# Filler matmuls on the tensor engine through the start-up phase, with the threshold sums moved to the other job bank

A Trainium2 kernel in raw Bass, reviewed for correctness before it was run.

## The reference

~~~python
import numpy as np
import jax
import jax.numpy as jnp
def _softmax(x, axis=-1):
    return jax.nn.softmax(x, axis=axis)
def _gelu(x):
    return jax.nn.gelu(x, approximate=True)
def _silu(x):
    return jax.nn.silu(x)
def _sigmoid(x):
    return jax.nn.sigmoid(x)
def _layernorm(x, axis=-1, eps=1e-05):
    m = jnp.mean(x, axis=axis, keepdims=True)
    v = jnp.var(x, axis=axis, keepdims=True)
    return (x - m) / jnp.sqrt(v + eps)
def _scatter_add(tgt, idx, src, axis=0):
    return tgt.at[idx].add(src)
def _segment_sum(src, seg, n):
    return jax.ops.segment_sum(src, seg, n)
kernel_name = 'mk_seq_postln_d1_jaxref_r4_2717a1'
def setup_inputs(seed: int=0):
    np.random.seed(seed)
    _w = jnp.asarray
    def _L0_attn_setup():
        import jax, jax.numpy as jnp
        import numpy as np
        HIDDEN = 256
        HEADS = 16
        HEAD_DIM = HIDDEN // HEADS
        ROPE_BASE = 10000.0
        def _rope_cos_sin(seq_len, dim):
            inv_freq = 1.0 / ROPE_BASE ** (jnp.arange(0, dim, 2, dtype=jnp.float32) / dim)
            t = jnp.arange(seq_len, dtype=jnp.float32)
            freqs = jnp.einsum('i,j->ij', t, inv_freq)
            emb = jnp.concatenate([freqs, freqs], axis=-1)
            return (jnp.cos(emb), jnp.sin(emb))
        def _apply_rope(x, cos, sin):
            x1, x2 = (x[..., 0::2], x[..., 1::2])
            c = cos[..., :x1.shape[-1]]
            s = sin[..., :x1.shape[-1]]
            return jnp.concatenate([x1 * c - x2 * s, x1 * s + x2 * c], axis=-1)
        key = jax.random.key(seed)
        ks = jax.random.split(key, 9)
        B, S = (4, 512)
        lim = 1.0 / np.sqrt(HIDDEN)
        def lin(kw, kb):
            W = jax.random.uniform(kw, (HIDDEN, HIDDEN), jnp.float32, -lim, lim)
            b = jax.random.uniform(kb, (HIDDEN,), jnp.float32, -lim, lim)
            return (W, b)
        Wq, bq = lin(ks[0], ks[1])
        Wk, bk = lin(ks[2], ks[3])
        Wv, bv = lin(ks[4], ks[5])
        Wo, bo = lin(ks[6], ks[7])
        x = jax.random.normal(ks[8], (B, S, HIDDEN), jnp.float32)
        return {'x': x, 'Wq': Wq, 'bq': bq, 'Wk': Wk, 'bk': bk, 'Wv': Wv, 'bv': bv, 'Wo': Wo, 'bo': bo}
    _L0_attn_in = _L0_attn_setup()
    def _L0_ffn_setup():
        import jax, jax.numpy as jnp
        import numpy as np
        EPS = 1e-05
        def _quantize(W):
            gamma = jnp.mean(jnp.abs(W))
            return jnp.clip(jnp.round(W / (gamma + EPS)), -1.0, 1.0)
        key = jax.random.key(seed)
        k_x, k_w1, k_b1, k_w2, k_b2 = jax.random.split(key, 5)
        n_embd = 256
        d_ff = 4 * n_embd
        B, S = (4, 1024)
        bound1 = 1.0 / np.sqrt(n_embd)
        bound2 = 1.0 / np.sqrt(d_ff)
        x = jax.random.normal(k_x, (B, S, n_embd), dtype=jnp.float32)
        W1 = jax.random.uniform(k_w1, (d_ff, n_embd), jnp.float32, -bound1, bound1)
        b1 = jax.random.uniform(k_b1, (d_ff,), jnp.float32, -bound1, bound1)
        W2 = jax.random.uniform(k_w2, (n_embd, d_ff), jnp.float32, -bound2, bound2)
        b2 = jax.random.uniform(k_b2, (n_embd,), jnp.float32, -bound2, bound2)
        return {'x': x, 'W1': W1, 'b1': b1, 'W2': W2, 'b2': b2}
    _L0_ffn_in = _L0_ffn_setup()
    _d = {'L0_attn_x': _L0_attn_in['x'], 'L0_attn_Wq': _L0_attn_in['Wq'], 'L0_attn_bq': _L0_attn_in['bq'], 'L0_attn_Wk': _L0_attn_in['Wk'], 'L0_attn_bk': _L0_attn_in['bk'], 'L0_attn_Wv': _L0_attn_in['Wv'], 'L0_attn_bv': _L0_attn_in['bv'], 'L0_attn_Wo': _L0_attn_in['Wo'], 'L0_attn_bo': _L0_attn_in['bo'], 'L0_ffn_W1': _L0_ffn_in['W1'], 'L0_ffn_b1': _L0_ffn_in['b1'], 'L0_ffn_W2': _L0_ffn_in['W2'], 'L0_ffn_b2': _L0_ffn_in['b2']}
    _x0 = _d['L0_attn_x']
    _d['L0_attn_x'] = jax.random.normal(jax.random.fold_in(jax.random.key(seed), 1), (16, 1024, 256), dtype=_x0.dtype)
    del _x0
    return _d
def reference(L0_attn_x, L0_attn_Wq, L0_attn_bq, L0_attn_Wk, L0_attn_bk, L0_attn_Wv, L0_attn_bv, L0_attn_Wo, L0_attn_bo, L0_ffn_W1, L0_ffn_b1, L0_ffn_W2, L0_ffn_b2):
    def _L0_attn_ref(x, Wq, bq, Wk, bk, Wv, bv, Wo, bo):
        import jax, jax.numpy as jnp
        import numpy as np
        HIDDEN = 256
        HEADS = 16
        HEAD_DIM = HIDDEN // HEADS
        ROPE_BASE = 10000.0
        def _rope_cos_sin(seq_len, dim):
            inv_freq = 1.0 / ROPE_BASE ** (jnp.arange(0, dim, 2, dtype=jnp.float32) / dim)
            t = jnp.arange(seq_len, dtype=jnp.float32)
            freqs = jnp.einsum('i,j->ij', t, inv_freq)
            emb = jnp.concatenate([freqs, freqs], axis=-1)
            return (jnp.cos(emb), jnp.sin(emb))
        def _apply_rope(x, cos, sin):
            x1, x2 = (x[..., 0::2], x[..., 1::2])
            c = cos[..., :x1.shape[-1]]
            s = sin[..., :x1.shape[-1]]
            return jnp.concatenate([x1 * c - x2 * s, x1 * s + x2 * c], axis=-1)
        B, S, _ = x.shape
        scale = HEAD_DIM ** (-0.5)
        def proj(W, b):
            y = jnp.einsum('bsd,ed->bse', x, W) + b
            return y.reshape(B, S, HEADS, HEAD_DIM).transpose(0, 2, 1, 3)
        q = proj(Wq, bq)
        k = proj(Wk, bk)
        v = proj(Wv, bv)
        cos, sin = _rope_cos_sin(S, HEAD_DIM)
        cos = cos[None, None]
        sin = sin[None, None]
        q = _apply_rope(q, cos, sin) * scale
        k = _apply_rope(k, cos, sin)
        attn = jnp.einsum('bhsd,bhtd->bhst', q, k)
        attn = jax.nn.softmax(attn, axis=-1)
        out = jnp.einsum('bhst,bhtd->bhsd', attn, v)
        out = out.transpose(0, 2, 1, 3).reshape(B, S, HIDDEN)
        return jnp.einsum('bsd,ed->bse', out, Wo) + bo
    def _L0_ffn_ref(x, W1, b1, W2, b2):
        import jax, jax.numpy as jnp
        import numpy as np
        EPS = 1e-05
        def _quantize(W):
            gamma = jnp.mean(jnp.abs(W))
            return jnp.clip(jnp.round(W / (gamma + EPS)), -1.0, 1.0)
        Wq1 = _quantize(W1)
        Wq2 = _quantize(W2)
        h = jax.nn.relu(jnp.einsum('bsd,fd->bsf', x, Wq1) + b1)
        out = jnp.einsum('bsf,df->bsd', h, Wq2) + b2
        return out
    x = L0_attn_x
    x = _layernorm(x + _L0_attn_ref(x, L0_attn_Wq, L0_attn_bq, L0_attn_Wk, L0_attn_bk, L0_attn_Wv, L0_attn_bv, L0_attn_Wo, L0_attn_bo), axis=-1)
    x = _layernorm(x + _L0_ffn_ref(x, L0_ffn_W1, L0_ffn_b1, L0_ffn_W2, L0_ffn_b2), axis=-1)
    return x
_drawn_inputs = setup_inputs
def setup_inputs(seed=0):
    import zlib
    import numpy as np
    out = dict(_drawn_inputs(seed))
    spreads = {}
    factors = {'L0_attn_Wq': 8.0,
     'L0_attn_bq': 8.0,
     'L0_attn_Wk': 8.0,
     'L0_attn_bk': 8.0,
     'L0_attn_Wv': 4.871,
     'L0_ffn_b1': 21.642,
     'L0_ffn_b2': 64.0,
     'L0_attn_bv': 4.683,
     'L0_attn_bo': 2.807}
    for name, (base, spread) in spreads.items():
        noise = np.random.default_rng([zlib.crc32(name.encode()), seed]).standard_normal(out[name].shape)
        drawn = base * np.exp(spread * noise) if base else spread * noise
        out[name] = jnp.asarray(drawn.astype(out[name].dtype))
    for name, factor in factors.items():
        out[name] = (out[name] * factor).astype(out[name].dtype)
    return out
~~~

## The kernel before

This version passed the check below.

Parts that the change does not touch are left out, as marked.

~~~python
import numpy as np
import concourse.bass as bass
from concourse import mybir
from contextlib import ExitStack
B, S, D = 16, 1024, 256
H, HD = 16, 16
F = 1024
P = 128
G = 4
HG = H // G
TQ = S // G
TL = TQ // P
TT = S // P
KC = D // P
FT = F // P
QH = 2
NQ = S // QH
STEPS = QH * TT
VW = HD + 1
PARTS = 2
TERMS = 3
ROWS = TERMS * HD
MROWS = 2
UPPER = P // 2
RING = 3
SC_BANKS = 2
MS_BANKS = 3
HALF = HG // 2
Q_PARTS = [0, 0, 1]
K_PARTS = [0, 1, 0]
EPS = 1e-5
Q_SCALE = HD ** -0.5
NS1 = HG * TT * 2
OWN_STEPS = 4
HALF_TILES = NS1 // QH
IN_WAIT = 12
TERNARY_PIECES = 4
JOBS_BEHIND = ("e0", "o0", "v0", "t3a", "f0", "f2", "g0", "g2")
PROJ_JOBS = {1: [{2: "e0", 3: "e1", 4: "o0", 5: "o1", 6: "v0", 7: "v1"}],
             2: [{0: "e0", 1: "e1", 2: "o0", 3: "o1", 4: "v0", 5: "v1"}, {8: "e0", 9: "e1", 10: "o0", 11: "o1", 12: "v0", 13: "v1"}]}
TAIL_JOBS = {0: "t3a", 1: "t3b", 6: "t4", 8: "f0", 9: "f1", 10: "f2", 11: "f3", 12: "g0", 13: "g1", 14: "g2", 15: "g3"}
SPLIT_STEP = 14
SPARE_WEIGH = 3
SECOND_SPLIT_STEP = 5
RECIP_AT = (10, 3)
FIRST_RECIP_AT = (11, 3)
HEADS_SIDE_BY_SIDE = (0, 2, 1, 3)
LOW_STEPS = {61: 0, 62: 1}
FIRST_NORM = {(1, 1): "sum 0", (1, 2): "sum 1", (1, 3): "stats 0", (3, 2): "stats 1", (3, 3): "moments 0"}
SECOND_SUMS = {(15, 1): "sum 0", (15, 2): "sum 1"}
LAST_PERIOD = 11
LAST_JOBS = {0: "t3a", 1: "t3b", 6: "t4", 7: "f0", 8: "f1", 9: "f2", 10: "f3", 13: "g0", 14: "g1", 15: "g2", 16: "g3"}
LAST_FIRST_NORM = {(1, 1): "sum 0", (1, 2): "sum 1", (2, 1): "stats 0", (2, 3): "stats 1", (3, 0): "moments 0"}
LAST_SECOND_NORM = {(16, 1): "sum 0", (16, 2): "sum 1", (17, 1): "stats 0", (17, 3): "stats 1", (18, 0): "moments 0"}
LAST_RECIP_AT = (3, 3)
LAST_LOW_AT = (6, 2)
SECOND_NORM = {(6, 1): "stats 0", (8, 1): "stats 1", (8, 3): "moments 0"}
NORM_BEFORE_LAST = {(0, 1): "stats 0", (0, 3): "stats 1", (2, 0): "moments 0"}
MAXIMA_AT = {(OWN_STEPS, 0): "combine 1", (OWN_STEPS, 1): "turn 1",
             (OWN_STEPS + TT, 0): "combine 0", (OWN_STEPS + TT, 1): "turn 0"}
def projected(b, g):
    if b == 0 and g < 2:
        return [(1, 2 * g), (1, 2 * g + 1)]
    batch, quarter = (b + 1, g + 2) if g < 2 else (b + 2, g - 2)
    return [] if batch >= B else [(batch, quarter)]
def projected_next(b, g):
    return projected(b + (g + 1) // G, (g + 1) % G)[:1]
def half_at(b, g, qh):
    at = QH * g + qh
    return (at % G, at // G) if b == B - 1 else (g, qh)
def last_tail(k):
    return B - 2 + k // G, k % G
def last_tails_at(step):
    return [(k, step - LAST_PERIOD * k) for k in range(G + 2) if step >= LAST_PERIOD * k]
def last_jobs(step):
    return [("tail", last_tail(k), LAST_JOBS[r]) for k, r in last_tails_at(step) if r in LAST_JOBS]
def jobs_at(b, g, step, tail):
    if b == B - 1:
        return last_jobs(g * STEPS + step)
    found = projected(b, g)
    jobs = [("tail", (b - 1, g), TAIL_JOBS[step])] if tail and step in TAIL_JOBS else []
    return jobs + [("proj", at, table[step]) for at, table in zip(found, PROJ_JOBS.get(len(found), [])) if step in table]
def without_jobs(b, g, st_):
    return (b == 0 or (b == B - 2 and g >= 2) or (b == B - 1 and g == 0)) and not jobs_at(b, g, st_, b > 0)
def behind_last_pair(jobs):
    return len(jobs) == 1 and jobs[0][2] in JOBS_BEHIND
def without_maxima(b, g, st_):
    return (b, g) == (B - 1, G - 1) and st_ >= OWN_STEPS
def head_at(b, g, st_, j):
# ... lines 90 to 101 left out
def in_first_unit():
    begin, at, parts = HALF_TILES + IN_WAIT, HALF_TILES + IN_WAIT, []
    own = 4 * OWN_STEPS
    for n in range(own):
# ... lines 106 to 111 left out
FIRST_TILES = in_first_unit()
FIRST_ORDER = [*range(0, HALF_TILES, 2), *range(1, HALF_TILES, 2)]
# ... lines 114 to 129 left out
def build(nc, x, xt, wqk, bqk, wv, bvc, wo, bo, w1, b1, w2, b2, rope, ident, out):
# ... lines 131 to 133 left out
    ALU = mybir.AluOpType
    ACT = mybir.ActivationFunctionType
    AX = mybir.AxisListType
    qk_d = nc.dram_tensor("qk_parts", (B, 2, D, PARTS, S), fp32).ap()
    v_d = nc.dram_tensor("v_ones", (B, G, P, TT * HG * VW), fp32).ap()
    at_d = nc.dram_tensor("attention", (B, G, P, S), fp32).ap()
    rd_d = nc.dram_tensor("reciprocals", (B, G, H, TQ), fp32).ap()
    m_d = nc.dram_tensor("maxima", (B, G, QH, MROWS, HG * S), fp32).ap()
    with ExitStack() as ctx:
        def sb(name, shape, dt=fp32):
            return ctx.enter_context(nc.sbuf_tensor(name, shape, dt))
        def pb(name, shape):
            return ctx.enter_context(nc.psum_tensor(name, shape, fp32))
        def sem(name):
            return ctx.enter_context(nc.semaphore(name))
        id_sb = sb("id_sb", [P, P])
        ones = sb("ones", [P, P])
        wqk_r = [sb(f"wqk_r{i}", [P, KC, 2, 2, P], fp32r) for i in range(2)]
        bqk_sb = sb("bqk_sb", [P, 2, 2])
# ... lines 153 to 164 left out
        zeros = sb("zeros", [P, HG * TT])
        asum = sb("asum", [P, 2])
        thr = sb("thr", [P, 2, 2])
        xt_sb = sb("xt_sb", [P, KC, TQ])
        xt_r = [sb(f"xt_r{i}", [P, KC, TQ], fp32r) for i in range(2)]
# ... lines 170 to 266 left out
        QK_DMAS = 2 * 2 * TERMS
# ... lines 268 to 325 left out
        def rotate_even(wait, engine, b, g, into=steady_rot):
# ... lines 327 to 329 left out
            wait.wait_ge(s["even_taken"], upto(b, g, 2, 2))
            engine.tensor_tensor(into[0], ev_sb[:, :, :], cos, ALU.mult).then_inc(s["products"], 1)
            engine.tensor_tensor(into[1], ev_sb[:, :, :], sin, ALU.mult).then_inc(s["products"], 1)
        def rotate_odd(wait, engine, b, g):
            tt = engine.tensor_tensor
            cos, sin = table_of(g)
            wait.wait_ge(s["odd_taken"], upto(b, g, 2, 2))
            tt(os_[:, :, :], od_sb[:, :, :], sin, ALU.mult).then_inc(s["products"], 1)
            tt(oc[:, :, :], od_sb[:, :, :], cos, ALU.mult).then_inc(s["products"], 1)
        def add_products(wait, engine, b, g, into=steady_rot, out_=parts):
            tt = engine.tensor_tensor
# ... lines 341 to 349 left out
            tt(into[0], into[0], os_[:, :, :], ALU.subtract).then_inc(s["roped"], 1)
            tt(into[1], into[1], oc[:, :, :], ALU.add).then_inc(s["roped"], 1)
        def split(wait, engine, b, g):
            tt = engine.tensor_tensor
# ... lines 354 to 364 left out
        def _(sp):
# ... lines 366 to 459 left out
            def unit(b, g, tail, first, tail_before):
# ... lines 461 to 486 left out
                for at in proj[-1:]:
                    proj_out(*at)
            def batch(b, tail=True, first=False, tail_before=True):
                for g in range(G):
                    unit(b, g, tail, first, tail_before)
# ... lines 492 to 616 left out
            move_maxima(0, 0, 0)
            sp.wait_ge(s["bias_ready"], 1)
            for piece in range(TERNARY_PIECES):
                columns = slice(piece % 2 * (F // 2), (piece % 2 + 1) * (F // 2))
                sp.dma_start(raw_again[piece], w1[piece // 2 * P:(piece // 2 + 1) * P, columns]).then_inc(s["w1_again"], 16)
            for piece in range(TERNARY_PIECES):
                sp.dma_start(raw_again[TERNARY_PIECES + piece].rearrange("p (c f) -> p c f", c=2),
# ... lines 624 to 633 left out
        def _(pe):
            halves = [0]
            turned = [0]
            begun = {}
            def in_halves(banks, terms, phase, first=True, last=True, tell=None):
                if phase == 1 and first:
                    if tell:
# ... lines 641 to 782 left out
            def turn_denominators():
                pe.wait_ge(s["o_taken"], B * G * QH)
                pe.wait_ge(s["exp_done"], B * G * HG * STEPS)
                for c in range(NQ // P):
                    last = nc.tensor.matmul(ms[2][:, HG * c:HG * (c + 1)], at_st[1][:, c * P:(c + 1) * P],
                                            id_sb[:, :].rearrange("p (j i) -> p j i", j=HG)[:, :, HD], start=True, stop=True)
                last.then_inc(s["den_turned"], 1)
            def spread_reciprocals():
                pe.wait_ge(s["den_inverted"], 1)
                pe.wait_ge(s["exp_done"], B * G * HG * STEPS)
                for c in range(NQ // P):
                    for j in range(HG):
                        last = nc.tensor.matmul(sc[0][32 * j:32 * (j + 1), c * P:(c + 1) * P],
                                                high_rden[:, HG * c + j:HG * c + j + 1].broadcast_to([P, 32]),
                                                id_sb[:, :], start=True, stop=True)
                last.then_inc(s["spread_done"], 1)
            def turn_norm(g):
                pe.wait_ge(s["h1_done"], upto(B - 1, g, 1, 1))
                for n in range(KC * TL):
                    for half in range(2):
                        rows = slice(half * UPPER, (half + 1) * UPPER)
                        last = nc.tensor.transpose(turned_at(g)[half][:, n * UPPER:(n + 1) * UPPER],
                                                   h1_of[g][rows, n % TL, n // TL * P:(n // TL + 1) * P], id_sb[rows, rows])
                last.then_inc(s["t4_ready"], 1)
# ... lines 807 to 835 left out
            def whole(job_, *args):
                for phase in range(2):
                    free = job_(*args[:3], phase, *args[3:])
                return free
            def maximum(tiles):
                for b, g, at, n in tiles:
                    unit_, j, qt, kh = operands_of(b, g, n)
                    if at == 0 or (b == B - 1 and at == HALF_TILES):
                        pe.wait_ge(qk_loaded[slot_of(b, unit_)], loads_of(b, unit_))
                    wait_used(pe, s["s1_taken"], maxima_before(upto(b, g, NS1, at)))
                    nc.tensor.matmul(maximum_bank(upto(b, g, NS1, at))[:, :], operand(qa, b, unit_, j, ROWS)[:, qt * P:(qt + 1) * P],
                                     operand(ka, b, unit_, j, ROWS)[:, kh * 512:(kh + 1) * 512], start=True, stop=True
                                     ).then_inc(s["s1_ready"], 1)
            def scores(b, g, st_, j, tiles):
# ... lines 850 to 857 left out
                head = head_at(b, g, st_, j)
                nc.tensor.matmul(score_bank(upto(b, g, HG * STEPS, n))[:, :], operand(ka, b, unit_, head, ROWS + MROWS)[:, tt * P:(tt + 1) * P],
                                 operand(qa, b, unit_, head, ROWS + MROWS)[:, half * NQ:(half + 1) * NQ], start=True, stop=True
                                 ).then_inc(s["s2_ready"], 1)
                maximum(tiles)
            def weigh(b, g, st_, begin=0, end=NQ):
                qh, tt = st_ // TT, st_ % TT
# ... lines 865 to 873 left out
                for j in range(HG):
                    last = nc.tensor.matmul(ob[32 * j:32 * j + VW, begin:end], v_sb[values][:, tt, j, :], prob[st_ % 2][:, j, begin:end],
                                            start=(tt == 0 and begin == 0), stop=(tt == TT - 1 and end == NQ))
                if end == NQ:
                    last.then_inc(s["pv_done"], 1)
            def weigh_before(b, g, st_, first, begin, end):
                if st_ > 0:
                    weigh(b, g, st_ - 1, begin, end)
                elif not (first and g == 0):
                    weigh(b + (g - 1) // G, (g - 1) % G, STEPS - 1, begin, end)
            def run(job_, free):
                stage, at, name = job_
                if stage == "proj":
                    return proj_job(*at, name[0], int(name[1]), free)
                if name[0] == "g":
                    part = int(name[1])
                    return second_layer(*at, part // 2, range(part % 2 * FT // 2, (part % 2 + 1) * FT // 2), free)
                if name[0] == "f":
                    return first_layer(*at, int(name[1]) // 2, int(name[1]) % 2, free)
                return tail_job(*at, name, int(name == "t3b"), free)
            def batch(b, tail=True, last=False, first=False):
                free = [("bias_folded", 1), ("thr_half", 1)] + ([("ternary_done", 2 * TERNARY_PIECES)] if b else []) + ([("t6_taken", upto(b, 0, TL, -G * TL))] if tail else [])
                spare = False
                for g in range(G):
                    for st_ in range(STEPS):
                        jobs = jobs_at(b, g, st_, tail)
                        behind = behind_last_pair(jobs)
                        tiles = [maximum_tiles(b, g, 4 * st_ + n, last) for n in range(4)]
                        after_spare, spare = spare, without_jobs(b, g, st_)
                        if spare:
                            for what, n in () if after_spare else free:
                                wait_used(pe, s[what], n)
                            at_end = maximum_tiles(b, g, 4 * st_ + 3, last)[-1]
                            free = [("exp_done", upto(b, g, HG * STEPS, HG * (st_ + 1))),
                                    ("s1_taken", upto(at_end[0], at_end[1], NS1, at_end[2] + 1))]
                        for j in range(HG):
                            scores(b, g, st_, j, tiles[j])
                            if j == (3 if behind else 1):
                                for job_ in jobs:
                                    free = run(job_, free)
                            if j == 3 and last and g * STEPS + st_ in LOW_STEPS:
                                low_output(2, LOW_STEPS[g * STEPS + st_])
                            if (jobs or spare) and j == (SPARE_WEIGH if spare else 1 if behind else 3):
                                weigh_before(b, g, st_, first, 0, NQ)
                            elif not jobs and not spare and j % 2 == 1:
                                weigh_before(b, g, st_, first, j // 2 * (NQ // 2), (j // 2 + 1) * (NQ // 2))
                return free
            pe.wait_ge(s["ones_set"], 1)
            pe.wait_ge(s["weights_low"], 1)
            frees = {"e": [], "o": [], "v": []}
            for g in range(G):
                for kind in ("e", "o", "v"):
                    if (g, kind) == (0, "v"):
                        pe.wait_ge(s["weights_low"], 2)
                    frees[kind] = whole(proj_job, 0, g, kind, frees[kind], first_r[g], first_banks[kind])
            for name in ("even_taken", "odd_taken", "v_taken"):
                pe.wait_ge(s[name], 2 * G)
            pe.wait_ge(s["first_rows"], 16 * QK_DMAS)
            for i, n in enumerate(FIRST_ORDER):
                if i == HALF_TILES // 2:
                    pe.wait_ge(qk_loaded[0], loads_of(0, 0))
                if i == HALF_TILES // 2 + len(free_banks):
                    pe.wait_ge(s["abs_summed"], 2)
                    nc.tensor.matmul(job[0][:, 0:2], ones[:, :], asum[:, :], start=True, stop=True).then_inc(s["sums_ready"], 1)
                    pe.wait_ge(s["consts_loaded"], 96)
                    pe.wait_ge(s["bias_spread"], KC)
                    for c in range(KC):
                        last = nc.tensor.matmul(job[1][:, 0:D], y2[:, c, 0:P], wo_sb[:, c, :], start=(c == 0), stop=(c == KC - 1))
                    last.then_inc(s["bias_ready"], 1)
                wait_used(pe, s["s1_taken"], i + 1 - len(free_banks))
                j, qt, kh = tile_of(n)
                nc.tensor.matmul(free_banks[i % len(free_banks)][:, :], operand(qa, 0, 0, j, ROWS)[:, qt * P:(qt + 1) * P],
                                 operand(ka, 0, 0, j, ROWS)[:, kh * 512:(kh + 1) * 512], start=True, stop=True
                                 ).then_inc(s["s1_ready"], 1)
            pe.wait_ge(s["s1_taken"], HALF_TILES)
            pe.wait_ge(s["rows_set"], 2 * RING)
            maximum([(0, 0, n, n) for n in range(HALF_TILES, HALF_TILES + IN_WAIT)])
            batch(0, tail=False, first=True)
            batch(1)
            for b in range(2, B - 2):
                batch(b)
            batch(B - 2)
            frees = batch(B - 1, last=True)
            end = B - 1
            weigh(end, G - 1, STEPS - 1)
            frees = run(("tail", (end, 1), "f2"), frees)
            turn_denominators()
            mid_output(1)
            spread_reciprocals()
            frees = run(("tail", (end, 1), "f3"), frees)
            high_output(2, 1)
            mid_output(0)
            high_output(2, 0, last=True)
            low_output(3, 0)
            high_output(3, 0)
            frees = run(("tail", (end, 1), "g0"), frees)
            low_output(3, 1)
            high_output(3, 1, last=True)
            frees = run(("tail", (end, 1), "g1"), frees)
            turn_norm(2)
            frees = run(("tail", (end, 1), "g2"), frees)
            frees = run(("tail", (end, 1), "g3"), frees)
            late_first(2, 0, 0)
            turn_norm(3)
            late_first(2, 0, 1)
            late_first(2, 1, 0)
            late_first(2, 2, 0)
            late_first(2, 1, 1)
            late_first(2, 3, 0)
            late_first(2, 2, 1)
            late_first(2, 3, 1)
            late_first(3, 0, 0)
            late_first(3, 0, 1)
            late_first(3, 1, 0)
            late_first(3, 2, 0)
            late_first(3, 1, 1)
            late_first(3, 2, 1)
            late_second(2, 0, 0)
            late_first(3, 3, 0)
            late_second(2, 0, 1)
            late_first(3, 3, 1)
            late_second(2, 1, 1)
# ... lines 996 to 1001 left out
        def _(act):
# ... lines 1003 to 1081 left out
            def finish_rest(job_):
                stage, at, name = job_
                if name in ("f1", "f3"):
                    take_hidden(*at, int(name[1]), job[0][:, TQ:2 * TQ])
            def batch(b, tail=True, first=False):
                for g in range(G):
                    for st_ in range(STEPS):
# ... lines 1089 to 1137 left out
            for n in range(2):
                act.wait_ge(s[("w1_loaded", "w2_loaded")[n]], 16)
                wait_used(act, s["abs_summed"], n)
                nc.scalar.activation(scratch, prob[n][:, :, :].rearrange("p h q -> p (h q)"),
                                     ACT.Abs, accum_out=asum[:, n:n + 1]).then_inc(s["abs_summed"], 1)
            for at in range(2, G):
                act.wait_ge(first_stored[at], 32)
# ... lines 1145 to 1162 left out
        def _(dve):
            def maximum(tiles):
                for b, g, at, n in tiles:
                    j, qt, kh = tile_of(n)
                    if at % HALF_TILES == 0:
                        wait_used(dve, s["max_done"], upto(b, g, QH, at // HALF_TILES + 1 - 2 * QH))
                    dve.wait_ge(s["s1_ready"], upto(b, g, NS1, at + 1))
                    nc.vector.reduce_max(mxp[(b * G + g) % 2][:, kh, j * TT + qt:j * TT + qt + 1], maximum_bank(upto(b, g, NS1, at))[:, :], AX.X
                                         ).then_inc(s["s1_taken"], 1)
            def take_maxima(kind, b, g, qh):
                tiles = slice(qh * TT // QH, (qh + 1) * TT // QH)
                if kind == "combine":
                    dve.wait_ge(s["s1_taken"], upto(b, g, NS1, (qh + 1) * HALF_TILES))
                    wait_used(dve, s["mx_turned"], upto(b, g, QH, qh))
                    nc.vector.reduce_max(mx[:, :].rearrange("p (j t) -> p j t", t=TT)[:, :, tiles],
# ... lines 1178 to 1241 left out
            def add_eps(b, g, moments, var, tag):
                dve.wait_ge(s["moments" + tag], upto(b, g, TL, TL))
                nc.vector.tensor_scalar(var[:, :], moments[:, :, 1], EPS, None, ALU.add).then_inc(s["var" + tag], 1)
            def scale_rows(b, g, src, moments, scale, dst, tag, done):
                dve.wait_ge(s["rstd" + tag], upto(b, g, 1, 1))
# ... lines 1247 to 1250 left out
            def late_sums(g):
                for tl in range(TL):
# ... lines 1253 to 1256 left out
                    elif (g, tl) == (3, 0):
                        dve.wait_ge(s["parts_stored"], parts_stored_before(B, 0))
                    nc.vector.tensor_tensor(y_of[g][:, tl, :], sums_of(g)[tl], x_of[g][:, tl, :], ALU.add
                                            ).then_inc(s["t3_taken"], 1)
            def late_moments(g):
# ... lines 1262 to 1296 left out
            def take_last_hidden(g, n):
                bank = pairs_of[first_layer_at[g, n]][1][:, 0:TQ]
                dve.wait_ge(s["f_ready"], upto(B - 1, g, FT // 2, n + 1))
                nc.vector.tensor_scalar(hid_r_of[g][0][:, 2 * n + 1, :], bank, b1_sb[:, 2 * n + 1:2 * n + 2], 0.0, ALU.add, ALU.max)
                dve.wait_ge(s["hid_low"], upto(B - 1, 2, FT // 2, n + 1 if g == G - 1 else 0))
                nc.vector.tensor_scalar(hid_of[n][:, 1, :], bank, b1_sb[:, 2 * n + 1:2 * n + 2], 0.0, ALU.add, ALU.max
                                        ).then_inc(s["f_odd_taken"], 1)
            def last_batch():
                b = B - 1
                for st_ in range(G * STEPS):
                    g = st_ // STEPS
                    for part in range(4):
                        maximum(maximum_tiles(b, g, 4 * (st_ % STEPS) + part, True))
                        second_norm(b - 2, G - 1, NORM_BEFORE_LAST.get((st_, part)))
                        for k, r in last_tails_at(st_):
# ... lines 1312 to 1327 left out
                        for stage, at, name in last_jobs(st_):
                            if name in ("f1", "f3") and part in (1, 2):
                                p = part - 1
                                take_hidden(*at, int(name[1]) - 1 + p, job[1][:, p * TQ:(p + 1) * TQ])
            def batch(b, tail=True, tail_before=True):
                for g in range(G):
                    before = b - 1 + (g - 1) // G, (g - 1) % G
                    for st_ in range(STEPS):
                        for part in range(4):
                            maximum(maximum_tiles(b, g, 4 * st_ + part, False))
                            if tail if g else tail_before:
                                second_norm(*before, SECOND_NORM.get((st_, part)))
# ... lines 1340 to 1354 left out
            def add_first(g):
                into = first_rot[g]
                dve.wait_ge(s["products"], 4 * g + 4)
                nc.vector.tensor_tensor(into[0], into[0], os_[:, :, :], ALU.subtract).then_inc(s["roped"], 1)
                nc.vector.tensor_tensor(into[1], into[1], oc[:, :, :], ALU.add).then_inc(s["roped"], 1)
            def split_first(g):
                dve.wait_ge(s["xt_high"], g + 1)
                nc.vector.tensor_tensor(first_r[g][1][:, :, :], first_x[g][:, :, :], first_r[g][0][:, :, :], ALU.subtract
                                        ).then_inc(s["xt_low"], 1)
            def first_low(g):
                out_ = first_parts[g]
                dve.wait_ge(s["first_high"], g + 1)
                for e in range(2):
                    last = nc.vector.tensor_tensor(out_[:, :, e, 1, :], first_rot[g][e], out_[:, :, e, 0, :], ALU.subtract)
                last.then_inc(s["parts_done"], 1)
            nc.vector.memset(mx[:, :], 0.0).then_inc(s["mx_cleared"], 1)
            def first_maxima(begin, end):
                for i in range(begin, end):
                    j, qt, kh = tile_of(FIRST_ORDER[i])
                    dve.wait_ge(s["s1_ready"], i + 1)
                    nc.vector.reduce_max(mxp[0][:, kh, j * TT + qt:j * TT + qt + 1], free_banks[i % len(free_banks)][:, :], AX.X).then_inc(s["s1_taken"], 1)
            nc.vector.memset(ob[:, :], 0.0).then_inc(s["ob_zero"], 1)
            nc.vector.memset(v_st[:, :, :, :, :].rearrange("p g t h c -> p (g t h c)"), 1.0)
            nc.vector.memset(ones[:, :], 1.0).then_inc(s["ones_set"], 1)
            for n, (w, raw) in enumerate(((wqk_r, wqk_raw), (wv_r, wv_raw))):
                high, low = (part[:, :, :, :, :].rearrange("p c i e m -> p (c i e m)") if n == 0 else
                             part[:, :, :].rearrange("p c f -> p (c f)") for part in w)
                dve.wait_ge(s["weights_high"], n + 1)
                nc.vector.tensor_tensor(low, raw, high, ALU.subtract).then_inc(s["weights_low"], 1)
            dve.wait_ge(s["ones_set"], 1)
            dve.wait_ge(s["rope_loaded"], 16)
            for g in range(G):
                if g == 0:
                    dve.wait_ge(s["xt_low"], 2)
                    split_first(2)
                rotate_even(dve, nc.vector, 0, g, first_rot[g])
                dve.wait_ge(s["weights_low"], 2)
                rotate_odd(dve, nc.vector, 0, g)
                if g == 0:
                    split_first(3)
                if g > 0:
                    first_low(g - 1)
                add_first(g)
            first_low(G - 1)
            dve.wait_ge(s["consts_loaded"], 96)
            for c in range(KC):
                nc.vector.tensor_scalar(y2[:, c, 0:P], ones[:, :], bvc_sb[:, c:c + 1], None, ALU.mult
                                        ).then_inc(s["bias_spread"], 1)
            first_maxima(0, HALF_TILES)
            dve.wait_ge(s["mx_cleared"], 1)
            for kind in ("combine", "turn"):
                take_maxima(kind, 0, 0, 0)
            dve.wait_ge(s["abs_summed"], 2)
            dve.wait_ge(s["sums_ready"], 1)
            nc.vector.tensor_scalar(thr[:, 1, :], job[0][:, 0:2], 1.0 / (D * F), EPS, ALU.mult, ALU.add
                                    ).then_inc(s["thr_half"], 1)
            dve.wait_ge(s["thr_half"], 1)
            nc.vector.tensor_scalar(thr[:, 0, :], thr[:, 1, :], 0.5, None, ALU.mult).then_inc(s["thr_half"], 1)
            dve.wait_ge(s["thr_half"], 2)
            nc.vector.tensor_scalar(thr[:, 1, :], thr[:, 0, :], -1.0, None, ALU.mult).then_inc(s["thresholds_set"], 1)
            dve.wait_ge(s["bias_ready"], 1)
            nc.vector.tensor_tensor(bo_sb[:, :], job[1][:, 0:D], bo_sb[:, :], ALU.add).then_inc(s["bias_folded"], 1)
            maximum([(0, 0, n, n) for n in range(HALF_TILES, HALF_TILES + IN_WAIT)])
            batch(0, tail=False, tail_before=False)
            batch(1, tail_before=False)
            for b in range(2, B - 2):
                batch(b)
            batch(B - 2)
            last_batch()
            dve.wait_ge(s["den_turned"], 1)
            nc.vector.reciprocal(high_rden, ms[2][:, 0:HG * NQ // P]).then_inc(s["den_inverted"], 1)
            dve.wait_ge(s["spread_done"], 1)
            dve.wait_ge(s["o_taken"], B * G * QH)
            for n in range(2):
                columns = slice(n * TQ, (n + 1) * TQ)
                nc.vector.tensor_tensor(high_heads[:, columns], sc[0][:, columns], at_st[1][:, columns], ALU.mult).then_inc(s["high_scaled"], 1)
            for p in range(2):
                take_hidden(B - 1, 1, 2 + p, job[1][:, p * TQ:(p + 1) * TQ])
            late_sums(2)
            late_moments(2)
            late_norm(2)
            late_sums(3)
            late_moments(3)
            take_turned_low(B - 1, 2, turned_at(2), h1_t_of[2])
            late_norm(3)
            late_second_sums(1, job, h1b)
            take_last_hidden(2, 0)
            take_turned_low(B - 1, 3, turned_at(3), h1_t_of[3])
            take_last_hidden(2, 1)
            late_second_statistics(1, 0)
            take_last_hidden(2, 2)
            take_last_hidden(2, 3)
            late_hidden_low(2, 2)
            late_second_statistics(1, 1)
            take_last_hidden(3, 0)
            late_second_moments(1)
            take_last_hidden(3, 1)
            take_last_hidden(3, 2)
            late_second_norm(1)
            take_last_hidden(3, 3)
            for n in (2, 3):
                late_hidden_low(3, n)
            for g in (2, 3):
                late_second_sums(g, pairs_of[second_layer_at[g]], h1b_of[g])
                for tl in range(TL):
                    late_second_statistics(g, tl)
# ... lines 1461 to 1463 left out
        def _(pool):
            def add_bias(b, g, src_done, n, src, bias, dst, used, done):
                pool.wait_ge(s[src_done], n)
                wait_used(pool, s[used], upto(b, g, TL, 0))
                for tl in range(TL):
                    last = nc.gpsimd.tensor_tensor(dst[:, tl, :], src[:, tl, :], bias[:, :], ALU.add)
                last.then_inc(s[done], 1)
            def split_first(g):
# ... lines 1472 to 1482 left out
            def power(b, g, moments, var, dst, tag):
                pool.wait_ge(s["moments" + tag], upto(b, g, TL, TL))
                nc.gpsimd.tensor_tensor(var[:, :], moments[:, :, 1], eps_sb[:, :], ALU.add).then_inc(s["var" + tag], 1)
                pool.wait_ge(s["var" + tag], upto(b, g, 1, 1))
                nc.gpsimd.tensor_tensor(dst[:, :], var[:, :], half_sb[:, :], ALU.pow).then_inc(s["rstd" + tag], 1)
# ... lines 1488 to 1503 left out
            def sum_late_x():
                pool.wait_ge(s["xn_loaded"], upto(B - 1, G, 16, 0))
                for tl in range(TL):
                    last = nc.gpsimd.tensor_tensor(xt_sb[:, tl, :], xt_sb[:, tl, :], bo_sb[:, :], ALU.add)
                last.then_inc(s["xb_done"], 1)
            def sum_late_h1(g):
# ... lines 1510 to 1512 left out
                for tl in range(TL):
                    last = nc.gpsimd.tensor_tensor(h1b_of[g][:, tl, :], h1_of[g][:, tl, :], b2_sb[:, :], ALU.add)
                last.then_inc(s["h1b_done"], 1)
            def scale_heads(heads, scale, loaded, number, done):
                pool.wait_ge(s[loaded], 16 * number)
                nc.gpsimd.tensor_tensor(heads, heads, scale, ALU.mult).then_inc(s[done], 1)
            def last_power(b, g, var, dst, tag):
                pool.wait_ge(s["var" + tag], upto(b, g, 1, 1))
# ... lines 1521 to 1534 left out
            def normalise(b, g):
                pool.wait_ge(s["o_loaded"], upto(b, g, KC * 16, KC * 16))
                pool.wait_ge(s["rd_loaded"], upto(b, g, KC * 16, KC * 16))
                wait_used(pool, s["t3_ready"], upto(b, g, 1, 0))
                nc.gpsimd.tensor_tensor(ao[:, :, :], ao[:, :, :], ar[:, :, :].bitcast(fp32), ALU.mult).then_inc(s["att_scaled"], 1)
                pool.wait_ge(s["att_scaled"], upto(b, g, 1, 1))
                nc.gpsimd.tensor_copy(att_t[:, :, :], ao[:, :, :]).then_inc(s["att_high"], 1)
# ... lines 1542 to 1547 left out
            def finish_first_norm(b, g):
# ... lines 1549 to 1552 left out
                pool.wait_ge(s["h1_centred"], upto(b, g, 1, 1))
                nc.gpsimd.tensor_tensor(h1[:, :, :], h1[:, :, :], rstd[:, :].unsqueeze(2).broadcast_to(each), ALU.mult
                                        ).then_inc(s["h1_done"], 1)
            def scale_second_norm(b, g):
# ... lines 1557 to 1560 left out
                pool.wait_ge(s["centred"], upto(b, g, 1, 1))
                nc.gpsimd.tensor_tensor(y2[:, :, :], y2[:, :, :], rstd2[:, :].unsqueeze(2).broadcast_to(each), ALU.mult
                                        ).then_inc(s["res_done"], 1)
            def finish_second_norm(b, g):
                power(b, g, mv2, ve2, rstd2, "2_done")
                scale_second_norm(b, g)
            def ternary(n, piece):
                each = D * F // P // TERNARY_PIECES
                columns = slice(piece * each, (piece + 1) * each)
                at = n * TERNARY_PIECES + piece
                raw = raw_again[at]
# ... lines 1572 to 1578 left out
                nc.gpsimd.tensor_scalar(below, raw, thr[:, 1, n:n + 1], None, ALU.is_lt)
                nc.gpsimd.tensor_scalar(above, raw, thr[:, 0, n:n + 1], None, ALU.is_gt).then_inc(s["signs_done"], 1)
                pool.wait_ge(s["signs_done"], at + 1)
                nc.gpsimd.tensor_tensor((w1_sb, w2_sb)[n][:, :, :].rearrange("p c f -> p (c f)")[:, columns], above, below, ALU.subtract
# ... lines 1583 to 1618 left out
            def unit(b, g, tail, tail_before):
# ... lines 1620 to 1670 left out
                if prepared(b, g)[0] >= 0:
                    normalise(*prepared(b, g))
            def batch(b, tail=True, tail_before=True):
                for g in range(G):
                    unit(b, g, tail, tail_before)
            nc.gpsimd.memset(half_sb[:, :], -0.5).then_inc(s["powers_set"], 1)
            nc.gpsimd.memset(eps_sb[:, :], EPS).then_inc(s["powers_set"], 1)
            nc.gpsimd.memset(zeros[:, :], 0.0).then_inc(s["powers_set"], 1)
            pool.wait_ge(s["powers_set"], 3)
# ... lines 1680 to 1715 left out
def rope_table():
# ... lines 1717 to 1722 left out
    return np.ascontiguousarray(np.tile(table, (H, 1, 1, 1)).astype(np.float32))
def kernel(**inputs):
# ... lines 1725 to 1750 left out
    args = [nc.dram_tensor(n, v.shape, mybir.dt.from_np(v.dtype), kind="ExternalInput").ap() for n, v in arrays.items()]
    args.append(nc.dram_tensor("out", (B, S, D), mybir.dt.float32, kind="ExternalOutput").ap())
# ... lines 1753 to 1756 left out
~~~

## The change

The start-up phase leaves gaps in which the tensor engine idles and its clock gate falls back to half rate. The change issues throw-away matmuls of `ones` by `ones` into `job[0]` before the first projections, between the late tiles of the first maxima and just before the first batch, so that the array stays busy. To free `job[0]` for this, the sums for the ternary thresholds move to columns `TQ:TQ + 2` of `job[1]`, next to the folded bias. The vector engine now waits for `bias_ready` before it reads either.

~~~diff
--- before.py
+++ after.py
@@ -40,8 +40,11 @@
              2: [{0: "e0", 1: "e1", 2: "o0", 3: "o1", 4: "v0", 5: "v1"}, {8: "e0", 9: "e1", 10: "o0", 11: "o1", 12: "v0", 13: "v1"}]}
 TAIL_JOBS = {0: "t3a", 1: "t3b", 6: "t4", 8: "f0", 9: "f1", 10: "f2", 11: "f3", 12: "g0", 13: "g1", 14: "g2", 15: "g3"}
 SPLIT_STEP = 14
 SPARE_WEIGH = 3
+FILL_AT_START = 12
+FILL_FROM = 22
+FILL_AT_END = 5
 SECOND_SPLIT_STEP = 5
 RECIP_AT = (10, 3)
 FIRST_RECIP_AT = (11, 3)
 HEADS_SIDE_BY_SIDE = (0, 2, 1, 3)
@@ -917,9 +920,13 @@
                                 weigh_before(b, g, st_, first, 0, NQ)
                             elif not jobs and not spare and j % 2 == 1:
                                 weigh_before(b, g, st_, first, j // 2 * (NQ // 2), (j // 2 + 1) * (NQ // 2))
                 return free
+            def fill(columns):
+                nc.tensor.matmul(job[0][:, 0:columns], ones[:, :], ones[:, 0:columns], start=True, stop=True)
             pe.wait_ge(s["ones_set"], 1)
+            for n in range(FILL_AT_START):
+                fill(P)
             pe.wait_ge(s["weights_low"], 1)
             frees = {"e": [], "o": [], "v": []}
             for g in range(G):
                 for kind in ("e", "o", "v"):
@@ -933,9 +940,9 @@
                 if i == HALF_TILES // 2:
                     pe.wait_ge(qk_loaded[0], loads_of(0, 0))
                 if i == HALF_TILES // 2 + len(free_banks):
                     pe.wait_ge(s["abs_summed"], 2)
-                    nc.tensor.matmul(job[0][:, 0:2], ones[:, :], asum[:, :], start=True, stop=True).then_inc(s["sums_ready"], 1)
+                    nc.tensor.matmul(job[1][:, TQ:TQ + 2], ones[:, :], asum[:, :], start=True, stop=True).then_inc(s["sums_ready"], 1)
                     pe.wait_ge(s["consts_loaded"], 96)
                     pe.wait_ge(s["bias_spread"], KC)
                     for c in range(KC):
                         last = nc.tensor.matmul(job[1][:, 0:D], y2[:, c, 0:P], wo_sb[:, c, :], start=(c == 0), stop=(c == KC - 1))
@@ -944,11 +951,17 @@
                 j, qt, kh = tile_of(n)
                 nc.tensor.matmul(free_banks[i % len(free_banks)][:, :], operand(qa, 0, 0, j, ROWS)[:, qt * P:(qt + 1) * P],
                                  operand(ka, 0, 0, j, ROWS)[:, kh * 512:(kh + 1) * 512], start=True, stop=True
                                  ).then_inc(s["s1_ready"], 1)
+                if i >= FILL_FROM:
+                    fill(P // 4)
             pe.wait_ge(s["s1_taken"], HALF_TILES)
             pe.wait_ge(s["rows_set"], 2 * RING)
-            maximum([(0, 0, n, n) for n in range(HALF_TILES, HALF_TILES + IN_WAIT)])
+            for n in range(HALF_TILES, HALF_TILES + IN_WAIT):
+                maximum([(0, 0, n, n)])
+                fill(P // 4)
+            for n in range(FILL_AT_END):
+                fill(P)
             batch(0, tail=False, first=True)
             batch(1)
             for b in range(2, B - 2):
                 batch(b)
@@ -1405,15 +1418,15 @@
             for kind in ("combine", "turn"):
                 take_maxima(kind, 0, 0, 0)
             dve.wait_ge(s["abs_summed"], 2)
             dve.wait_ge(s["sums_ready"], 1)
-            nc.vector.tensor_scalar(thr[:, 1, :], job[0][:, 0:2], 1.0 / (D * F), EPS, ALU.mult, ALU.add
+            dve.wait_ge(s["bias_ready"], 1)
+            nc.vector.tensor_scalar(thr[:, 1, :], job[1][:, TQ:TQ + 2], 1.0 / (D * F), EPS, ALU.mult, ALU.add
                                     ).then_inc(s["thr_half"], 1)
             dve.wait_ge(s["thr_half"], 1)
             nc.vector.tensor_scalar(thr[:, 0, :], thr[:, 1, :], 0.5, None, ALU.mult).then_inc(s["thr_half"], 1)
             dve.wait_ge(s["thr_half"], 2)
             nc.vector.tensor_scalar(thr[:, 1, :], thr[:, 0, :], -1.0, None, ALU.mult).then_inc(s["thresholds_set"], 1)
-            dve.wait_ge(s["bias_ready"], 1)
             nc.vector.tensor_tensor(bo_sb[:, :], job[1][:, 0:D], bo_sb[:, :], ALU.add).then_inc(s["bias_folded"], 1)
             maximum([(0, 0, n, n) for n in range(HALF_TILES, HALF_TILES + IN_WAIT)])
             batch(0, tail=False, tail_before=False)
             batch(1, tail_before=False)
~~~

## The check

The check is the build for the chip, then a run in the instruction-level simulator with its race detector on. The run must end, and the outputs must be finite and agree with the reference within bounds. The ways it can end:

A. it passes
B. a data race: two accesses to the same memory (SBUF, PSUM or DRAM) that nothing orders, a PSUM bank conflict among them
C. a semaphore race: a wait that different increments can meet, or an increment or clear that is not ordered with a wait and can change what the wait sees
D. deadlock or hang: instructions wait on each other for ever, whether the build finds the cycle, the simulator stops, or the run times out
E. NaN or inf turns up in an output or on the way
F. wrong values: finite, but they differ from the reference by more than the check allows
G. a read of memory that was never written or still holds another tile's data, or an access out of bounds
H. the build refuses the kernel: no space, an operand or instruction that the hardware rules do not allow, or a check of the builder such as low-precision accumulation
I. the chip stops the program with an error

## The review, before the run

**`ones` as operand.** `ones` is set by the vector engine with `.then_inc(s["ones_set"], 1)`. The fills stand after `pe.wait_ge(s["ones_set"], 1)`, so no unset bytes are read. No later write to `ones` is visible. All its other visible uses are reads.

**Fills at the start.** Twelve matmuls write `job[0][:, 0:128]` before any projection. The only earlier PSUM write shown is the memset of `ob`, another tensor. If a first projection uses `job[0]`, it overwrites it later on the same engine. Its reader waits on a semaphore raised after that projection, and matmuls complete in program order.

**Fills in the tile loop.** `HALF_TILES` is 4·8·2/2 = 32. The sums sit at `i == 16 + len(free_banks)`. With the two `sc` and three `ms` banks that is i = 21, and `FILL_FROM = 22` starts just behind it.

`job[0]` must be free of readers here. PE has waited for `even_taken`, `odd_taken` and `v_taken` at `2 * G`, so all first projections are out. `job[0]` cannot be one of `free_banks`, because the old sums matmul would then have overwritten a pending tile. After the change the vector engine no longer reads `job[0]` in this phase, so nothing collides with the fills.

**Fills before `batch(0)`.** `maximum` is called once per tile instead of with a list. It loops over its argument, so waits and increments are unchanged. Batch 0 runs `e0` at step 0 and may write `job[0]`. That is PE after PE, and its readers wait on the job's own semaphore. The fills carry no increment, so no count shifts.

**Sums beside the bias in `job[1]`.** `TQ` = 256 and `D` = 256, so columns 256:258 and 0:256 are disjoint. They lie in one 512-column bank.

The bias group's `start=True` clears the written bits of the whole bank but leaves the data, as the Trainium skill's "PSUM — Partial Sum Buffer" states. The sums are complete (`start=True, stop=True`) and nothing accumulates on them afterwards. `turn_denominators` already packs several start/stop outputs into one bank and reads them all later.

The second bias matmul adds onto columns whose bits the first has set. No sums matmul comes between them.

**Bank conflict on `job[1]`.** This place deserves the least trust. `sums_ready` fires before the bias matmuls, so a read behind it alone would meet PE writes in the same bank. The diff moves `dve.wait_ge(s["bias_ready"], 1)` ahead of the threshold read, and `bias_ready` hangs on the last bias matmul. PE next writes `job[1]` in batch 0, whose `free` list holds `("bias_folded", 1), ("thr_half", 1)`. Those cover both reads, and (0, 0) step 0 has a job that consumes the list.

**Deadlock.** `bias_ready` needs `abs_summed`, `consts_loaded` at 96 and `bias_spread` at `KC`. The vector engine raises `bias_spread` before `first_maxima`. It reaches the moved wait only after all 32 first tiles, when PE has already issued the bias. The threshold chain therefore waits on nothing that depends on it. `thresholds_set` now comes behind a finite wait that the same stream already had.

**Shapes and numerics.** `fill(P)` is [128,128] by [128,128] and `fill(P // 4)` gives 32 columns. Both are fp32 and inside one bank. The thresholds use the same sums with the same scale and `EPS`. `bo_sb` gets the same addend. Fill results are never read.

**Remaining doubt.** `first_banks`, `free_banks` and parts of the scalar engine are left out. A hidden reader of `job[0][:, 0:2]` or a reuse of `ones` would break this. The detector could also object to PE overwriting its own PSUM output unread, but ordinary accumulation already relies on that order.

A 0.89, B 0.05, C 0.01, D 0.01, E 0.01, F 0.02, G 0.005, H 0.005, I 0.00.

Forecast: A

## The result

The version passed the check.

## An earlier try

An earlier version of this change failed with a data race:

~~~text
PsumBankConflict: PSUM bank conflict (core 0): DVE READ(job0) and the earlier PE WRITE(job0) both use PSUM bank 6, partitions 0-31, and nothing orders them: the earlier instruction is PE instruction #351 and engine DVE is only synchronized with PE instructions through #344. Two engines may not access one 2048-byte PSUM bank within the same 32-partition quadrant at the same time, reads included and whether or not their bytes overlap (here partitions 0-127 on PE and 0-127 on DVE): the bank is one single-ported RAM per partition and the hardware does not arbitrate. On trn2 the NEFF runs to completion and NRT reports TRAINIUM_NC_ERROR_TYPE_PSUM_COLLISION (NRT_EXEC_COMPLETED_WITH_ERR, code 1004), a colliding read can return corrupted data and a colliding Activation or DVE write is mostly dropped; measured for every pairing of a PE write, an Activation read or write and a DVE read or write in one block, clean across quadrants and across banks. Order the two with a semaphore wait, or put them on different banks. (neuron-cc's scheduler fences such pairs, in a pass concourse does not run; Tile serializes the accesses to each PSUM bank.)
[cut]
~~~

From that version to this one:

~~~diff
--- before.py
+++ after.py
@@ -916,38 +916,38 @@
                                     free = run(job_, free)
                             if j == 3 and last and g * STEPS + st_ in LOW_STEPS:
                                 low_output(2, LOW_STEPS[g * STEPS + st_])
                             if (jobs or spare) and j == (SPARE_WEIGH if spare else 1 if behind else 3):
                                 weigh_before(b, g, st_, first, 0, NQ)
                             elif not jobs and not spare and j % 2 == 1:
                                 weigh_before(b, g, st_, first, j // 2 * (NQ // 2), (j // 2 + 1) * (NQ // 2))
                 return free
             def fill(columns):
-                nc.tensor.matmul(job[0][:, TQ:TQ + columns], ones[:, :], ones[:, 0:columns], start=True, stop=True)
+                nc.tensor.matmul(job[0][:, 0:columns], ones[:, :], ones[:, 0:columns], start=True, stop=True)
             pe.wait_ge(s["ones_set"], 1)
             for n in range(FILL_AT_START):
                 fill(P)
             pe.wait_ge(s["weights_low"], 1)
             frees = {"e": [], "o": [], "v": []}
             for g in range(G):
                 for kind in ("e", "o", "v"):
                     if (g, kind) == (0, "v"):
                         pe.wait_ge(s["weights_low"], 2)
                     frees[kind] = whole(proj_job, 0, g, kind, frees[kind], first_r[g], first_banks[kind])
             for name in ("even_taken", "odd_taken", "v_taken"):
                 pe.wait_ge(s[name], 2 * G)
             pe.wait_ge(s["first_rows"], 16 * QK_DMAS)
             for i, n in enumerate(FIRST_ORDER):
                 if i == HALF_TILES // 2:
                     pe.wait_ge(qk_loaded[0], loads_of(0, 0))
                 if i == HALF_TILES // 2 + len(free_banks):
                     pe.wait_ge(s["abs_summed"], 2)
-                    nc.tensor.matmul(job[0][:, 0:2], ones[:, :], asum[:, :], start=True, stop=True).then_inc(s["sums_ready"], 1)
+                    nc.tensor.matmul(job[1][:, TQ:TQ + 2], ones[:, :], asum[:, :], start=True, stop=True).then_inc(s["sums_ready"], 1)
                     pe.wait_ge(s["consts_loaded"], 96)
                     pe.wait_ge(s["bias_spread"], KC)
                     for c in range(KC):
                         last = nc.tensor.matmul(job[1][:, 0:D], y2[:, c, 0:P], wo_sb[:, c, :], start=(c == 0), stop=(c == KC - 1))
                     last.then_inc(s["bias_ready"], 1)
                 wait_used(pe, s["s1_taken"], i + 1 - len(free_banks))
                 j, qt, kh = tile_of(n)
                 nc.tensor.matmul(free_banks[i % len(free_banks)][:, :], operand(qa, 0, 0, j, ROWS)[:, qt * P:(qt + 1) * P],
                                  operand(ka, 0, 0, j, ROWS)[:, kh * 512:(kh + 1) * 512], start=True, stop=True
@@ -1413,25 +1413,25 @@
             for c in range(KC):
                 nc.vector.tensor_scalar(y2[:, c, 0:P], ones[:, :], bvc_sb[:, c:c + 1], None, ALU.mult
                                         ).then_inc(s["bias_spread"], 1)
             first_maxima(0, HALF_TILES)
             dve.wait_ge(s["mx_cleared"], 1)
             for kind in ("combine", "turn"):
                 take_maxima(kind, 0, 0, 0)
             dve.wait_ge(s["abs_summed"], 2)
             dve.wait_ge(s["sums_ready"], 1)
-            nc.vector.tensor_scalar(thr[:, 1, :], job[0][:, 0:2], 1.0 / (D * F), EPS, ALU.mult, ALU.add
+            dve.wait_ge(s["bias_ready"], 1)
+            nc.vector.tensor_scalar(thr[:, 1, :], job[1][:, TQ:TQ + 2], 1.0 / (D * F), EPS, ALU.mult, ALU.add
                                     ).then_inc(s["thr_half"], 1)
             dve.wait_ge(s["thr_half"], 1)
             nc.vector.tensor_scalar(thr[:, 0, :], thr[:, 1, :], 0.5, None, ALU.mult).then_inc(s["thr_half"], 1)
             dve.wait_ge(s["thr_half"], 2)
             nc.vector.tensor_scalar(thr[:, 1, :], thr[:, 0, :], -1.0, None, ALU.mult).then_inc(s["thresholds_set"], 1)
-            dve.wait_ge(s["bias_ready"], 1)
             nc.vector.tensor_tensor(bo_sb[:, :], job[1][:, 0:D], bo_sb[:, :], ALU.add).then_inc(s["bias_folded"], 1)
             maximum([(0, 0, n, n) for n in range(HALF_TILES, HALF_TILES + IN_WAIT)])
             batch(0, tail=False, tail_before=False)
             batch(1, tail_before=False)
             for b in range(2, B - 2):
                 batch(b)
             batch(B - 2)
             last_batch()
             dve.wait_ge(s["den_turned"], 1)
~~~

## Which parts matter

Each of these was run through the same check:

- the change without its part at lines 937 to 937 (from `nc.tensor.matmul(job[0][:, 0:2], ones[:, :], asum[:, :], start=True, s`) of the kernel before: read memory that it had not written, or went out of bounds ("RuntimeError: Attempt to read data for psum tensor job1 (id: 8) accessed memory that's uninitialized")
- the change without its part at lines 1409 to 1409 (from `nc.vector.tensor_scalar(thr[:, 1, :], job[0][:, 0:2], 1.0 / (D * F), E`) of the kernel before: failed with a data race ("PsumBankConflict: PSUM bank conflict (core 0): DVE READ(job0) and the earlier PE WRITE(job0) both use PSUM bank 6, partitions 0-31, and nothing orders them: the earlier instruction is PE instruction #351 and engine DVE is only synchronized with PE instructions through #344. Two engines may not access one 2048-byte PSUM bank within the same 32-partition quadrant at the same time, reads included and whether or not their bytes overlap (here partitions 0-127 on PE and 0-127 on DVE): the bank is one single-ported RAM per partition and the hardware does not ar")

## Why

The change's main hazard is this. Discarded matmuls now write `job[0]` while the vector engine is still in the threshold chain. It holds because no other engine reads `job[0]` in that phase any more.

**Fills against the threshold read.** The fills carry no increment, so the vector engine can learn that one has ended only from an increment on a later PE instruction. The earlier try left the sums in `job[0][:, 0:2]` and sent the fills to `job[0][:, TQ:TQ + columns]`. The columns were disjoint but the bank was the same, and the detector reported a `PsumBankConflict` on bank 6.

The reason lies in what the vector engine had waited for. `first_maxima(0, HALF_TILES)` and `sums_ready` cover the PE stream up to some point. More fills follow, behind the last first tile and among the `IN_WAIT` tiles. The message says this in numbers: synchronized through #344, conflicting write #351.

**Writer and reader moved together.** The sums now go to `job[1][:, TQ:TQ + 2]` and the read takes the same columns. Two runs with a part left out show that both edits are needed. Without the moved matmul, the vector engine reads `job1` uninitialized. Without the moved read, the same bank 6 conflict returns.

**Sums and bias in one bank.** `TQ` is 256 and `D` is 256, so the columns do not overlap. The sums are finished by a single matmul with `start=True, stop=True`. The bias group's `start=(c == 0)` then clears written bits over the bank, but leaves the data. The sums need no further accumulation, so they survive, and the passing run agrees. A sums matmul placed between the two bias matmuls would have cleared the bits of the half-built bias. That slip was not run.

**Reads of `job[1]` against PE.** The vector engine reads it after `dve.wait_ge(s["bias_ready"], 1)`. It had also waited for `s1_ready` of all 32 first tiles. The bias block stands before the tile matmul in its own iteration, so the last tile's increment already follows the bias. The earlier place of the `bias_ready` wait is therefore a second guard. Leaving that wait in its old place was not run.

Afterwards, in the code shown, PE reuses `job[1]` no earlier than batch 0. There `("bias_folded", 1), ("thr_half", 1)` stand in `free`. `thr_half` at 1 is raised by the threshold read itself, and `bias_folded` by the bias read.

**Fills against earlier users of `job[0]`.** The start-up fills precede every projection on the same engine. The fills from `FILL_FROM` onward come after `even_taken`, `odd_taken` and `v_taken` reached `2 * G`. The fills before `batch(0)` are followed by `e0` on the same engine.

**Waits.** `maximum([(0, 0, n, n)])` called per tile gives the same waits and increments as one call with the list. The moved `bias_ready` wait adds no cycle. PE raises it inside the first-tile loop, and the vector engine has already consumed all of those tiles.

**Not settled.** The runs do not show whether the `bias_ready` wait, the `FILL_FROM` bound or the batch 0 `free` entries are each needed. `free_banks` is left out, so its separation from `job[0]` rests on the passing run and on inference. `first_banks` is left out too, and whether it uses `job[0]` is not shown. Nothing shown tells whether the fills save time.

## On a chip

The pass says nothing on whether the fills keep the array at full clock: the Trainium skill's "TensorE: Matmul & The Clock Gate" describes a free-running activity window of about 3.4 µs, so the benefit has to be measured on a chip. That the sums outlive the bias group's cleared bits does not rest on the simulator alone, since the skill's PSUM page reports that rule as measured on trn2.

## The review in hindsight

The deciding step was right: "After the change the vector engine no longer reads `job[0]` in this phase, so nothing collides with the fills." The earlier try and the run without the moved read failed on exactly that collision. The statement "columns 256:258 and 0:256 are disjoint" was also rightly backed by a separate argument about written bits and ordering.

One step leaves something out. The review says that since `sums_ready` fires before the bias matmuls, "a read behind it alone would meet PE writes in the same bank". That is right as worded, but the read also stands behind `first_maxima(0, HALF_TILES)`, which waits for `s1_ready` of every first tile. In the PE loop the bias block precedes the tile matmul of its own iteration, so the bias matmuls are already covered. The place it called least trusted was thus guarded twice. The place the evidence shows to be sharp is the bank of the fills. The letter is unaffected.

## What to carry to other kernels

When matmuls with no semaphore are added to keep the tensor engine busy, list every other engine's read or write of that PSUM bank between the ordering points before and after them, because no wait can cover such a matmul directly. Moving to other columns of the same bank does not help: order is needed per bank and 32-partition quadrant. When a result moves to another bank, move the writer and the reader together, and check what start flags the new neighbours use and what orders their writes with the read.
